# A change to a kernel

A Trainium2 kernel in raw Bass. Each change is traced through the code before it is run; then its result is given, and at the end why.

## The inputs

From the reference program:

~~~python
kernel_name = 'mk_prb_d1_jaxref_r8_c9dc63'
_drawn_inputs = setup_inputs
def setup_inputs(seed: int=0):
    np.random.seed(seed)
    _w = jnp.asarray
    def _L0_attn_setup():
        import jax, jax.numpy as jnp
        import numpy as np
        HEADS = 16
        SCALE = 8.0
        EPS = 1e-12
        def _l2norm(t):
            n = jnp.sqrt(jnp.sum(t * t, axis=-1, keepdims=True))
            return t / jnp.maximum(n, EPS)
        key = jax.random.key(seed)
        k0, k1, k2, k3, k4 = jax.random.split(key, 5)
        b, n, d = (1, 512, 128)
        w_scale = 1.0 / np.sqrt(d)
        return {'x': jax.random.normal(k0, (b, n, d), dtype=jnp.float32), 'Wq': jax.random.normal(k1, (d, d), dtype=jnp.float32) * w_scale, 'Wk': jax.random.normal(k2, (d, d), dtype=jnp.float32) * w_scale, 'Wv': jax.random.normal(k3, (d, d), dtype=jnp.float32) * w_scale, 'Wo': jax.random.normal(k4, (d, d), dtype=jnp.float32) * w_scale}
    _L0_attn_in = _L0_attn_setup()
    def _L0_ffn_setup():
        import jax, jax.numpy as jnp
        import numpy as np
        B, S, H, M, E, K = (4, 256, 128, 512, 8, 2)
        key = jax.random.key(seed)
        ks = jax.random.split(key, 6)
        x = jax.random.normal(ks[0], (B, S, H), dtype=jnp.float32)
        Wr = jax.random.normal(ks[1], (E, H), dtype=jnp.float32) * (1.0 / np.sqrt(H))
        W1 = jax.random.normal(ks[2], (E, M, H), dtype=jnp.float32) * np.sqrt(2.0 / (H + M))
        b1 = jax.random.normal(ks[3], (E, M), dtype=jnp.float32) * 1e-06
        W2 = jax.random.normal(ks[4], (E, H, M), dtype=jnp.float32) * np.sqrt(2.0 / (H + M))
        b2 = jax.random.normal(ks[5], (E, H), dtype=jnp.float32) * 1e-06
        return {'x': x, 'Wr': Wr, 'W1': W1, 'b1': b1, 'W2': W2, 'b2': b2}
    _L0_ffn_in = _L0_ffn_setup()
    _d = {'L0_attn_x': _L0_attn_in['x'], 'L0_attn_Wq': _L0_attn_in['Wq'], 'L0_attn_Wk': _L0_attn_in['Wk'], 'L0_attn_Wv': _L0_attn_in['Wv'], 'L0_attn_Wo': _L0_attn_in['Wo'], 'L0_ffn_Wr': _L0_ffn_in['Wr'], 'L0_ffn_W1': _L0_ffn_in['W1'], 'L0_ffn_b1': _L0_ffn_in['b1'], 'L0_ffn_W2': _L0_ffn_in['W2'], 'L0_ffn_b2': _L0_ffn_in['b2']}
    _x0 = _d['L0_attn_x']
    _d['L0_attn_x'] = jax.random.normal(jax.random.fold_in(jax.random.key(seed), 1), (16, 512, 128), dtype=_x0.dtype)
    del _x0
    return _d
def setup_inputs(seed=0):
    import zlib
    import numpy as np
    out = dict(_drawn_inputs(seed))
    spreads = {}
    factors = {}
    for name, (base, spread) in spreads.items():
        noise = np.random.default_rng([zlib.crc32(name.encode()), seed]).standard_normal(out[name].shape)
        drawn = base * np.exp(spread * noise) if base else spread * noise
        out[name] = jnp.asarray(drawn.astype(out[name].dtype))
    for name, factor in factors.items():
        out[name] = (out[name] * factor).astype(out[name].dtype)
    return out
~~~

## The kernel

This version passes the check below. Parts that the changes do not touch are left out, as marked.

~~~python
from contextlib import ExitStack
import concourse.bass as bass
from concourse import mybir
P = 128
ALU = mybir.AluOpType
ACT = mybir.ActivationFunctionType
AX = mybir.AxisListType
F32 = mybir.dt.float32
F16 = mybir.dt.float16
I32 = mybir.dt.int32
def build(nc, x, Wq, Wk, Wv, Wo, Wr, W1, b1, W2_, b2, out):
    NB, N, D = x.shape
    E, M, _ = W1.shape
    H, DH = 16, D // 16
    TB = N // P
    T = NB * TB
    QH, NQ = 4, H // 4
    MC = M // P
    TOPK = 2
    FJ = 2
    FT = FJ * P
    FSH = FT.bit_length() - 1
# ... lines 23 to 28 stand in the diff
    WV0, WEND = E + 2 * D, E + 3 * D
    B1C, W2C, B2C = M, M + MC, 2 * M + MC
    WX = B2C + D
    ST = 4 * TB
# ... lines 33 to 35 left out
    PARTS = [(0, 0, P, P, N - P), (0, 0, 0, 0, P), (1, 1, P, P, N - P), (3, 1, 0, 3 * P, P), (2, 4, 0, 2 * P, 2 * P)]
    KEPT = [0, 2, 1, 3, 4]
    VW = 2 * DH + 2
    with ExitStack() as ctx:
        def sb(name, shape, dt=F32):
            return ctx.enter_context(nc.sbuf_tensor(name, shape, dt))
        def sem(name):
            return ctx.enter_context(nc.semaphore(name))
        def sems(names):
            return [sem(n) for n in names.split()]
# ... lines 46 to 49 left out
        xn_rows = dram("xn_rows", [NB, N, D])
        xn_cols = dram("xn_cols", [NB, D, N])
        slot_x = dram("slot_x", [SLOTS + E * FT, D])
        slot_y = dram("slot_y", [SLOTS, D])
        identf = sb("identf", [P, P])
        identh = sb("identh", [P, P], F16)
        before = sb("before", [P, P], F16)
        ones = sb("ones", [P, P], F16)
# ... lines 58 to 65 stand in the diff
        wexp = sb("wexp", [P, E, WX])
        b1n = sb("b1n", [E * MC, P])
        acc = sb("acc", [P, T, D])
        xs = sb("xs", [P, 2, 2, TB, D])
# ... lines 70 to 75 left out
        logits = sb("logits", [P, T, E])
        norms = sb("norms", [P, T, NQK])
        totals = xs[:, 0, 0].rearrange("p t d -> p (t d)").bitcast(F16)[:, 0:T * E].rearrange("p (c n) -> p c n", n=P)
# ... lines 79 to 83 left out
        hot = sb("hot", [P, TOPK, T, E])
        both = sb("both", [P, T, E], F16)
        spent = sb("spent", [P, ST, E])
        mark = sb("mark", [P, ST, E])
        top = sb("top", [P, TOPK, ST])
# ... lines 89 to 99 stand in the diff
        xt = sb("xt", [P, N])
        rnb = sb("rnb", [P, TB, NQK])
        qn = sb("qn", [P, NQK, DH])
        dup = sb("dup", [P, TB, 2, H, 4 * DH], F16)
        qks = sb("qks", [P, 2, 2, NQ, N], F16)
# ... lines 105 to 109 left out
        on = turn[:, N:2 * N].rearrange("p (t d) -> p t d", t=TB)
        ot = turn[:, 2 * N:3 * N]
        later = turn[:, 0:T * E * T * E // P // 2].bitcast(F16).rearrange("p (c t e) -> p c t e", t=T, e=E)
        idx = sb("idx", [P, 2, TB, TOPK], I32)
        rows = sb("rows", [P, 2, TOPK, TB, D])
        mine = rows[:, 0, 1].rearrange("p t (u e) -> p (t u) e", e=E)
        place = rows[:, 1, 1].rearrange("p t (u e) -> p (t u) e", e=E)
        flat_rows = rows[:].rearrange("p a c t d -> p (a c t d)")
# ... lines 118 to 126 stand in the diff
        psum = ctx.enter_context(nc.psum_tensor("psum", [P, 8, 512], F32))
        score = [psum[:, 2 * s:2 * s + 2, :].rearrange("p a b -> p (a b)") for s in range(2)]
        ps_o, ps_pa, ps_pc = psum[:, 4, :], psum[:, 5, :], psum[:, 7, :]
        made, zero_made = sems("made zero_made")
        w_in, wv_in, acc_in, b1_in, b2_in, wn_in = sems("w_in wv_in acc_in b1_in b2_in wn_in")
        rows_out = pair("rows_out")
        xs_in, cols_out = [pair("xs_in0"), pair("xs_in1")], [pair("cols_out0"), pair("cols_out1")]
        stats, mv_ready, std_ready, rstd_ready, xn_ready = sems("stats mv_ready std_ready rstd_ready xn_ready")
        tr_done, xts_ready, joint_done, sq_ready, ss_ready = sems("tr_done xts_ready joint_done sq_ready ss_ready")
        norms_ready, zeroed, padded, halves, sel, selected = sems("norms_ready zeroed padded halves sel selected")
        wtr_done, wt_ready, btr_done, bt_ready = sems("wtr_done wt_ready btr_done bt_ready")
        r_step, counted, totals_read, placed = sems("r_step counted totals_read placed")
# ... lines 139 to 144 stand in the diff
        scored, exp_done, masked, masked2 = sems("scored exp_done masked masked2")
        v_ready, pv_done, o_evac, otr_done = sems("v_ready pv_done o_evac otr_done")
        rs_done, norm_done, ontr_done, ot_ready = sems("rs_done norm_done ontr_done ot_ready")
        outp_done, added, idx_ready, combined, stored = sems("outp_done added idx_ready combined stored")
        rows_in, moved, xg_in, y_out = pair("rows_in"), pair("moved"), pair("xg_in"), pair("y_out")
        xgtr_done, xgt_ready, w1_ready, w2_ready, hid_done = sems("xgtr_done xgt_ready w1_ready w2_ready hid_done")
        gelu_done, y_done, ys_ready = sems("gelu_done y_done ys_ready")
        block = ctx.enter_context(nc.Block())
        def some(count):
            return not isinstance(count, int) or count > 0
        def counted_by(eng, count):
            return count if isinstance(count, int) else eng.to_reg(count)
        def known(i, value):
            return isinstance(i, int) and i == value
        def at(i, n=1):
            return slice(i, i + n) if isinstance(i, int) else bass.ds(i, n)
        def batch_rows(t, b):
            return t.rearrange("b (t p) d -> p (b t) d", p=P)[:, at(TB * b, TB), :]
# ... lines 163 to 174 left out
        def attention(eng, body, between):
            for b in range(3):
                body(b, b % 2)
            with eng.Fori(1, HALF // 2 - 1) as i:
                body(2 * i + 1, 1)
                body(2 * i + 2, 0)
            body(HALF - 1, 1)
            between()
            body(HALF, 0, second=True)
            with eng.Fori(HALF // 2, NB // 2 - 2) as i:
                body(2 * i + 1, 1, second=True)
                body(2 * i + 2, 0, second=True)
            body(NB - 3, 1, second=True)
            body(NB - 2, 0, second=True)
            body(NB - 1, 1, second=True, last=True)
        def expert_tiles(eng, step):
            for k in range(4):
                step(k, k % 2)
            with eng.Fori(2, FFN_TILES // 2 - 1) as i:
                step(2 * i, 0)
                step(2 * i + 1, 1)
            for k in range(2 * (FFN_TILES // 2 - 1), FFN_TILES):
                step(k, k % 2)
        @block.sync
        def _(sp):
# ... lines 200 to 218 left out
            def step(i, par, j):
                if not known(i, 0):
                    store(i - 1, 1 - par)
                load_weights(i)
                if not (known(i, NB // 2 - 2) or known(i, NB // 2 - 1)):
                    load_x(i + 2, par)
# ... lines 225 to 240 left out
            b2_all = b2.rearrange("e d -> (e d)").rearrange("(a e d) -> a e d", a=1, e=E).broadcast_to([P, E, D])
            sp.dma_start(wexp[:, :, B2C:WX], b2_all).then_inc(b2_in, 16)
            sp.wait_ge(zero_made, 1)
            spare = slot_x.rearrange("(u p) d -> p u d", p=P)[:, TOPK * T:SLOTS // P, :]
            nothing = zeros[:].rearrange("p (a d) -> p a d", a=1).broadcast_to([P, SLOTS // P - TOPK * T, D])
            sp.dma_start(spare, nothing).then_inc(zeroed, 16)
            for s in range(2):
# ... lines 248 to 260 stand in the diff
                sp.wait_ge(made, 1)
                sp.wait_ge(dup_done, tiles)
                if some(b - 1):
                    sp.wait_ge(scored, units)
                sp.wait_ge(made, 1)
# ... lines 266 to 271 left out
            for e in range(E):
                k = sp.value_load(last_i[0:1, e:e + 1], min_val=0, max_val=FFN_TILES + E - 1)
                nothing = zeros[:].rearrange("p (a d) -> p a d", a=1).broadcast_to([P, FJ, D])
                sp.dma_start(tile_rows(slot_x, k), nothing).then_inc(padded, 16)
            def load_acc(first, tiles):
# ... lines 277 to 300 stand in the diff
                sp.dma_start(xg[:, s], tile_rows(slot_x, k)).then_inc(xg_in[s], 16)
            def store_tile(k, s):
                sp.wait_ge(ys_ready, k + 1)
# ... lines 304 to 313 stand in the diff
                        store_tile(k - 1, 1 - s)
                    if known(k, 3):
# ... lines 316 to 328 stand in the diff
            pool.memset(zeros[:], 0.0).then_inc(zero_made, 1)
            pool.memset(identf[:], 1.0)
            pool.memset(identh[:], 1.0)
            pool.memset(before[:], 1.0)
# ... lines 333 to 339 stand in the diff
                pool.affine_select(out=m[:], in_=m[:], compare_op=ALU.is_equal, fill=0.0, base=0,
                                   pattern=[[-1, P]], channel_multiplier=1)
            pool.affine_select(out=before[:], in_=before[:], compare_op=ALU.is_gt, fill=0.0, base=0,
                               pattern=[[1, P]], channel_multiplier=-1)
# ... lines 344 to 350 stand in the diff
            for c in range(T * E // P):
                same = residue[:].rearrange("p (a e) -> p a e", a=1).broadcast_to([P, T, E])
                ins = pool.affine_select(out=later[:, c], in_=same, compare_op=ALU.is_gt, fill=0.0, base=-P * c,
                                         pattern=[[E, T], [1, E]], channel_multiplier=-1)
            ins.then_inc(later_ready, 1)
            def sum_squares(i):
                for s in range(2):
                    b = 2 * i + s
                    src = sq[:, s].rearrange("p t (h d) -> p t h d", d=DH)
                    count = counted_by(pool, TB * (b + 1))
                    pool.wait_ge(made, 1)
                    pool.wait_ge(sq_ready, count)
                    if some(b):
                        count = counted_by(pool, b)
                        pool.wait_ge(ss_ready, count)
                    pool.tensor_tensor(half_sums, src[:, :, :, 0:4], src[:, :, :, 4:8], ALU.add).then_inc(halves, 1)
# ... lines 367 to 372 left out
                    pool.tensor_tensor(sums[:, s], quarter_sums[:, :, :, 0], quarter_sums[:, :, :, 1], ALU.add)\
                        .then_inc(ss_ready, 1)
            def step(i, par, j):
                if not known(i, 0):
# ... lines 377 to 406 stand in the diff
                pool.wait_ge(exp_done, count)
            def mask_inner(n, w, u):
                exps_done(UN * n + u + 1)
                p = prob[:, w % 2, KEPT[u], :].rearrange("p (r a c) -> p r a c", r=2, c=P)[:, :, 0:2]
                pool.affine_select(out=p, in_=p, compare_op=ALU.is_ge, fill=0.0, base=0,
                                   pattern=[[0, 2], [0, 2], [1, P]], channel_multiplier=-1).then_inc(masked, 1)
            def mask_first(n, w):
                exps_done(UN * n + 3)
                p = prob[:, w % 2, 0:2, :].rearrange("p u (r c) -> p (u r) c", r=2)[:, :, 0:P]
                pool.affine_select(out=p, in_=p, compare_op=ALU.is_ge, fill=0.0, base=0,
                                   pattern=[[0, QH], [1, P]], channel_multiplier=-1).then_inc(masked, 1)
            def body(b, par, second=False, last=False):
                if known(b, HALF):
                    for s in range(2):
                        pool.wait_ge(y_out[s], 16 * ((FFN_TILES + 1 - s) // 2))
                for w in range(NQ):
                    n = NQ * b + w
                    for half in range(2):
# ... lines 425 to 428 left out
                            mask_inner(n, w, 3)
                        slot = 2 * w + half
# ... lines 431 to 442 stand in the diff
                for s in range(2):
                    act.wait_ge(mv_ready, 2 * i + s + 1)
# ... lines 445 to 459 left out
            def step(i, par, j):
                for s in range(2):
                    act.wait_ge(tr_done, 2 * i + s + 1)
                    if some(16 * j):
                        act.wait_ge(cols_out[par][s], 16 * j)
                        act.wait_ge(joint_done, TB * (2 * i + s - 3))
                    act.copy(xts[:, par, s], psum[:, s, :]).then_inc(xts_ready, 1)
                if not known(i, 0):
                    squares(i - 1, 0)
                if not known(i, NB // 2 - 1):
                    deviation(i + 1)
                if not known(i, 0):
                    squares(i - 1, 1)
                if not (known(i, 0) or known(i, 1)):
                    roots(i - 2)
                for k in range(2):
                    act.wait_ge(wtr_done, 2 * i + k + 1)
                    w = wexp[:, at(i), k * W2C:k * W2C + M]
                    act.copy(w, psum[:, 6 + k, :].rearrange("p (a m) -> p a m", a=1)).then_inc(wt_ready, 1)
# ... lines 479 to 510 left out
            def between():
                copy_o(2 * HALF - 1)
                act.wait_ge(selected, T // ST)
                act.activation(gapx[:, 0, :], gap[:], ACT.Exp).then_inc(gap_exp, 1)
                expert_tiles(act, gelus)
# ... lines 516 to 518 left out
        def _(pe):
# ... lines 520 to 529 left out
            def step(i, par, j):
                for s in range(2):
                    pe.wait_ge(xn_ready, 2 * i + s + 1)
                    if some(2 * i + s - 1):
                        pe.wait_ge(xts_ready, 2 * i + s - 1)
                    for t in range(TB):
                        mm = pe.transpose(psum[:, s, t * P:(t + 1) * P], xns[:, s, t, :], identf[:])
                    mm.then_inc(tr_done, 1)
                if known(i, 1):
                    pe.wait_ge(w_in, 48)
                if not known(i, 0):
                    joint(i - 1, 1 - par)
                pe.wait_ge(wn_in, 32 * (i + 1))
                if some(2 * i):
                    pe.wait_ge(wt_ready, 2 * i)
                for c in range(MC):
                    mm = pe.transpose(psum[:, 6, c * P:(c + 1) * P], w1n[:, c, :], identf[:])
                mm.then_inc(wtr_done, 1)
                for c in range(MC):
                    mm = pe.transpose(psum[:, 7, c * P:(c + 1) * P], w2n[:, c * P:(c + 1) * P], identf[:])
                mm.then_inc(wtr_done, 1)
# ... lines 551 to 614 left out
            def turn_on(b):
                pe.wait_ge(norm_done, 2 * (b + 1))
                for t in range(TB):
                    mm = pe.transpose(ps_pc[:, t * P:(t + 1) * P], on[:, t, :], identf[:])
                mm.then_inc(ontr_done, 1)
            def out_project(b, projected):
                pe.wait_ge(ot_ready, b + 1)
                pe.wait_ge(proj_evac, projected)
                for t in range(TB):
                    mm = pe.matmul(ps_pa[:, t * D:(t + 1) * D], ot[:, t * P:(t + 1) * P], wo[:],
                                   start=True, stop=True)
                mm.then_inc(outp_done, 1)
# ... lines 627 to 631 left out
            pe.wait_ge(sq_ready, T)
# ... lines 633 to 637 left out
            pe.wait_ge(selected, T // ST)
            flat_both = both[:].rearrange("p t e -> p (t e)")
            for c in range(T * E // P):
                mm = pe.matmul(ps_o[:, c * P:(c + 1) * P], flat_both[:, c * P:(c + 1) * P], ones[:],
                               start=True, stop=True)
            mm.then_inc(counted, 1)
# ... lines 644 to 650 stand in the diff
                mm = pe.matmul(ps_pc, totals[:, c, :], later[:, c].rearrange("p t e -> p (t e)"),
                               start=False, stop=(c == T * E // P - 1))
            mm.then_inc(placed, 1)
            pe.wait_ge(bt_ready, 1)
            pe.wait_ge(v_ready, 1)
            def body(b, par, second=False, last=False):
                if known(b, HALF):
                    pe.wait_ge(gelu_done, MC * FFN_TILES)
                    pe.wait_ge(ys_ready, FFN_TILES)
                for w in range(NQ):
# ... lines 661 to 663 left out
                    if w == 1 and not known(b, 0):
# ... lines 665 to 667 left out
                    elif w == 3:
                        if some(2 * b):
# ... lines 670 to 676 stand in the diff
                            pe.wait_ge(v_ready, b + 1)
                            if known(b, 0):
# ... lines 679 to 736 left out
                def step(k, s):
                    if not isinstance(k, int) or k + 1 < FFN_TILES:
                        turn_x(k + 1, 1 - s)
                    hidden(k, s)
                    if not known(k, 0):
                        outputs(k - 1, 1 - s)
# ... lines 743 to 752 left out
        def _(dve):
# ... lines 754 to 821 left out
            def step(i, par, j):
                normalise(i, par)
                if not known(i, NB // 2 - 1):
                    statistics(i + 1, 1 - par, j + par)
                if known(i, 3):
                    dve.wait_ge(made, 3)
                if par == 1 and not known(i, 1):
                    select(j - 1, 0)
                if par == 0 and not (known(i, 0) or known(i, 2)):
                    select(j - 2, 1)
# ... lines 832 to 839 left out
            def next_step():
                nonlocal steps
                steps += 1
                return steps
            def prepare(b, t):
# ... lines 845 to 876 left out
                dve.tensor_tensor(k_to[:, :, 1, :, :], k32, k_to[:, :, 0, :, :], ALU.subtract).then_inc(dup_done, 1)
# ... lines 878 to 886 left out
            for c in range(TOPK):
                select(T // ST - 1, c)
# ... lines 889 to 892 left out
            dve.tensor_copy(totals.rearrange("p c n -> p (c n)"), ps_o).then_inc(totals_read, 1)
            for t in range(2, TB):
# ... lines 895 to 935 stand in the diff
                with nc.allow_low_precision(reason="one number that isn't zero, and whole"):
                    dve.tensor_reduce(slots[:, :, c], mine, AX.X, ALU.add).then_inc(r_step, 1)
                dve.wait_ge(r_step, next_step())
# ... lines 939 to 952 stand in the diff
                dve.tensor_tensor(p, p, causal[:].rearrange("p (a c) -> p a c", a=1).broadcast_to([P, QH, P]), ALU.mult)\
                    .then_inc(masked2, 1)
            def divide(k, half):
                dve.wait_ge(otr_done, k + 1)
                o = ps_pc.rearrange("p (t c x) -> p t c x", t=TB, c=QH)
# ... lines 958 to 962 left out
                dve.tensor_tensor(to, o[:, :, :, 0:VW].rearrange("p t c (j y) -> p t c j y", j=2)[:, :, :, :, 0:DH],
                                  rs[:].rearrange("p t c (j a) -> p t c j a", a=1).broadcast_to([P, TB, QH, 2, DH]),
                                  ALU.mult).then_inc(norm_done, 1)
            def add_attention(b, combines):
                dve.wait_ge(outp_done, b + 1)
                if some(combines):
                    dve.wait_ge(combined, combines)
                if known(b, 0):
# ... lines 971 to 990 stand in the diff
                        mask2(n - 1, (w - 1) % NQ)
                    if w == 0:
                        if not known(b, 0):
                            copy_v(b)
                        if not last:
                            prepare(b + 1, 0)
                            prepare(b + 1, 1)
                    elif w == 1:
                        if not known(b, 0):
                            divide(2 * b - 1, 1)
                        if not known(b, 0):
# ... lines 1002 to 1004 left out
                            dve.tensor_copy(ot, ps_pc).then_inc(ot_ready, 1)
                        if not last:
                            prepare(b + 1, 2)
                    elif w == 2:
                        if not last:
                            prepare(b + 1, 3)
                    else:
                        if some(b):
# ... lines 1013 to 1021 stand in the diff
                dve.tensor_scalar(gapx[:, 1], gapx[:, 0], 1.0, None, ALU.add).then_inc(r_step, 1)
                dve.wait_ge(r_step, next_step())
                dve.reciprocal(gate[:, 0], gapx[:, 1]).then_inc(r_step, 1)
                dve.wait_ge(r_step, next_step())
                dve.tensor_tensor(gate[:, 1], gate[:, 0], gapx[:, 0], ALU.mult).then_inc(r_step, 1)
                dve.wait_ge(r_step, next_step())
# ... lines 1028 to 1030 left out
                dve.wait_ge(pv_done, NQ * HALF - 1)
                def copy_w1(k, s):
# ... lines 1033 to 1036 left out
                    dve.tensor_copy(ws[:, s:s + 1, 0:W2C], wexp[:, at(e), 0:W2C]).then_inc(w1_ready, 1)
# ... lines 1038 to 1043 left out
                def copy_x(k, s):
# ... lines 1045 to 1047 left out
                    dve.tensor_copy(xgt[:, s, :], psum[:, 4 + s, 0:FT]).then_inc(xgt_ready, 1)
                def copy_y(k, s):
                    dve.wait_ge(y_done, k + 1)
                    if some(8 * (k - s)):
                        dve.wait_ge(y_out[s], 8 * (k - s))
# ... lines 1053 to 1058 left out
                def step(k, s):
                    more = not isinstance(k, int) or k + 1 < FFN_TILES
                    if more:
                        e = copy_w1(k + 1, 1 - s)
                        copy_x(k + 1, 1 - s)
                    if not known(k, 0):
# ... lines 1065 to 1082 stand in the diff
    import numpy as _np
    import concourse.bacc as _bacc
    from concourse.bass_utils import run_bass_kernel_spmd as _run
# ... lines 1086 to 1096 left out
~~~

## The check

Each version is built for the chip and then run in the instruction-level simulator with its race detector on. The run must end, and the outputs must be finite and agree with the reference within bounds. A version can fail by a data race, a semaphore race, a deadlock, NaN or inf, wrong values, a read of memory that it has not written, or a refusal by the build. The simulator fills memory that was never written with NaN and refuses most reads of bytes that still belong to an earlier tile.

## Change 1, to the kernel above

~~~diff
--- before.py
+++ after.py
@@ -23,6 +23,10 @@
     FFN_TILES = (TOPK * NB * N + E * (FT - 1)) // FT
     SLOTS = FFN_TILES * FT
     HALF = NB // 2
+    EARLY = (TOPK * HALF * N - E * (FT - 1) + FT - 1) // FT
+    COVER = (TOPK * HALF * N + E * (FT - 1)) // FT
+    BACK0 = COVER + 7
+    MOVES = TB * TOPK
     SCALE, NORM_EPS, LN_EPS = 8.0, 1e-12, 1e-5
     UP = 64.0
     NQK = 2 * H
@@ -58,8 +62,7 @@
         causal = sb("causal", [P, P])
         zeros = sb("zeros", [P, D])
         back = sb("back", [P, E])
-        starts = sb("starts", [P, FFN_TILES])
-        consti = sb("consti", [P, E + FFN_TILES], I32)
+        consti = sb("consti", [P, E + 1], I32)
         residue = sb("residue", [P, E], F16)
         wall = sb("wall", [P, WEND])
         wo = sb("wo", [P, D])
@@ -89,11 +92,20 @@
         rank = sb("rank", [P, TOPK, ST])
         gap = sb("gap", [P, T])
         gapx = sb("gapx", [P, 2, T])
-        cnt = sb("cnt", [P, 5, 2 * E])
-        cnti = sb("cnti", [P, 2, E], I32)
+        cnt = sb("cnt", [P, 5, 3, 2 * E])
+        cnti = sb("cnti", [P, 3, E], I32)
+        counts = sb("counts", [P, 2, E])
+        upto = sb("upto", [P, 4, E])
+        ends = sb("ends", [P, 3, E])
+        begins = sb("begins", [P, 3, E])
+        jumps = sb("jumps", [P, 2, E])
+        tile_at = sb("tile_at", [P, 1])
+        weight = sb("weight", [P, 3 * E])
+        past = sb("past", [P, 3 * E])
+        expert = sb("expert", [P, 1])
+        pick = sb("pick", [P, P], F16)
         slots = sb("slots", [P, T, TOPK], I32)
         gate = sb("gate", [P, TOPK, T])
-        tile_f = sb("tile_f", [P, 2, FFN_TILES])
         tile_i = sb("tile_i", [P, FFN_TILES], I32)
         lastf = sb("lastf", [P, 4, E])
         last_i = sb("last_i", [P, E], I32)
@@ -118,9 +130,10 @@
         half_sums = flat_rows[:, 0:512].rearrange("p (t h d) -> p t h d", t=TB, h=NQK)
         quarter_sums = flat_rows[:, 512:768].rearrange("p (t h d) -> p t h d", t=TB, h=NQK)
         sums = flat_rows[:, 1024:1280].rearrange("p (s t h) -> p s t h", s=2, t=TB)
-        xg = flat_rows[:, 0:2 * FT].rearrange("p (s j d) -> p s j d", s=2, j=FJ)
-        xgt = flat_rows[:, 2 * FT:4 * FT].rearrange("p (s n) -> p s n", s=2)
-        ys = flat_rows[:, 4 * FT:6 * FT].rearrange("p (s j d) -> p s j d", s=2, j=FJ)
+        flat_xs = xs[:].rearrange("p a s t d -> p (a s t d)")
+        xg = flat_xs[:, 0:2 * FT].rearrange("p (s j d) -> p s j d", s=2, j=FJ)
+        xgt = flat_xs[:, 2 * FT:4 * FT].rearrange("p (s n) -> p s n", s=2)
+        ys = flat_xs[:, 4 * FT:6 * FT].rearrange("p (s j d) -> p s j d", s=2, j=FJ)
         hs = flat_prob[:, 0:2 * MC * FT].rearrange("p (s c n) -> p s c n", s=2, c=MC)
         ws = flat_prob[:, 2 * MC * FT:2 * MC * FT + 2 * WX].rearrange("p (s w) -> p s w", s=2)
         assert 2 * MC * FT + 2 * WX <= UN * UW and D == P and NB * TB * E == 512
@@ -139,6 +152,7 @@
         lasts_ready, routed = sems("lasts_ready routed")
         residue_ready, later_ready = sems("residue_ready later_ready")
         gap_exp, = sems("gap_exp")
+        pick_ready, picked, plan_ready = sems("pick_ready picked plan_ready")
         xt_in, proj_done, rn_done, qn_done, proj_evac = sems("xt_in proj_done rn_done qn_done proj_evac")
         hi_done, dup_done = sems("hi_done dup_done")
         qk_turned = [sem(f"qk_turned{t}") for t in range(TB)]
@@ -248,13 +262,13 @@
                 for par in range(2):
                     sp.wait_ge(cols_out[par][s], 16 * (NB // 4))
                 sp.wait_ge(rows_out[s], 16 * (NB // 2))
-            def load_rows(b, j):
-                if some(16 * TB * TOPK * b):
-                    sp.wait_ge(moved[j], 16 * TB * TOPK * b)
-                sp.dma_start(rows[:, j, 0], batch_rows(xn_rows, 2 * b + j)).then_inc(rows_in[j], 16)
+            def load_rows(m, j):
+                if some(8 * MOVES * (m - j)):
+                    sp.wait_ge(moved[j], 8 * MOVES * (m - j))
+                sp.dma_start(rows[:, j, 0], batch_rows(xn_rows, m)).then_inc(rows_in[j], 16)
             sp.wait_ge(norms_ready, NB)
             load_rows(0, 0)
-            load_rows(0, 1)
+            load_rows(1, 1)
             load_xt(1)
             def turn_qk(b, t, par):
                 tiles, units = counted_by(sp, TB * b + t + 1), counted_by(sp, UN * NQ * (b - 1))
@@ -277,24 +291,27 @@
                 acc_rows = x.rearrange("b (t p) d -> p (b t) d", p=P)
                 sp.dma_start(acc[:, first:first + tiles, :], acc_rows[:, first:first + tiles, :]).then_inc(acc_in, 16)
             load_acc(0, T // 2)
+            def store_out(m):
+                sp.wait_ge(added, m + 1)
+                sp.dma_start(batch_rows(out, m), acc[:, at(TB * m, TB), :]).then_inc(stored, 16)
             def body(b, par, second=False, last=False):
-                if second and not known(b, HALF):
-                    count = counted_by(sp, 2 * TB * TOPK * (b - HALF))
-                    sp.wait_ge(made, 1)
-                    sp.wait_ge(combined, count)
-                    sp.wait_ge(added, b - 1)
-                    k = 2 * (b - HALF - 1)
-                    sp.dma_start(batch_rows(out, k), acc[:, at(TB * k, TB), :]).then_inc(stored, 16)
-                    sp.dma_start(batch_rows(out, k + 1), acc[:, at(TB * (k + 1), TB), :]).then_inc(stored, 16)
                 if not last:
                     for t in range(TB):
                         turn_qk(b + 1, t, 1 - par)
                 if not (last or known(b, HALF - 1)):
                     if not known(b, NB - 2):
                         load_xt(b + 2)
-                    if not second:
-                        load_rows(b + 1, 0)
-                        load_rows(b + 1, 1)
+                if not second:
+                    if not known(b, 0):
+                        load_rows(b + 1, 1 - par)
+                else:
+                    if not known(b, HALF):
+                        count = counted_by(sp, MOVES * (b - 1))
+                        sp.wait_ge(made, 1)
+                        sp.wait_ge(combined, count)
+                        store_out(b - HALF - 1)
+                        if not known(b, HALF + 1):
+                            store_out(b - 2)
             def load_tile(k, s):
                 if some(k - 1):
                     sp.wait_ge(xgtr_done, k - 1)
@@ -304,10 +321,14 @@
                 sp.dma_start(tile_rows(slot_y, k), ys[:, s]).then_inc(y_out[s], 16)
             def between():
                 for j in range(2):
-                    sp.wait_ge(moved[j], 16 * TB * TOPK * HALF)
+                    sp.wait_ge(moved[j], 8 * MOVES * HALF)
                 for k in range(3):
                     load_tile(k, k % 2)
+                load_rows(HALF + 1, 1)
                 def step(k, s):
+                    if isinstance(k, int) and k + 3 == EARLY:
+                        for j in range(2):
+                            sp.wait_ge(moved[j], 8 * MOVES * NB)
                     if not isinstance(k, int) or k + 3 < FFN_TILES:
                         load_tile(k + 3, 1 - s)
                     if not known(k, 0):
@@ -316,13 +337,21 @@
                         load_xt(HALF + 1)
                     if isinstance(k, int) and k < 4:
                         load_acc(T // 2 + T // 8 * k, T // 8)
-                expert_tiles(sp, step)
+                    if isinstance(k, int) and k % 3 == 1 and HALF + 1 + k // 3 < NB and k > 3:
+                        load_rows(HALF + 1 + k // 3, (HALF + 1 + k // 3) % 2)
+                for k in range(2 * ((EARLY - 1) // 2)):
+                    step(k, k % 2)
+                with sp.Fori((EARLY - 1) // 2, FFN_TILES // 2 - 1) as i:
+                    step(2 * i, 0)
+                    step(2 * i + 1, 1)
+                for k in range(2 * (FFN_TILES // 2 - 1), FFN_TILES):
+                    step(k, k % 2)
                 store_tile(FFN_TILES - 1, (FFN_TILES - 1) % 2)
             attention(sp, body, between)
-            sp.wait_ge(combined, 2 * TB * TOPK * (NB - HALF))
-            sp.wait_ge(added, NB)
-            for k in (NB - 2, NB - 1):
-                sp.dma_start(batch_rows(out, k), acc[:, at(TB * k, TB), :]).then_inc(stored, 16)
+            sp.wait_ge(combined, MOVES * NB)
+            store_out(HALF - 1)
+            store_out(NB - 2)
+            store_out(NB - 1)
             sp.wait_ge(stored, 16 * NB)
         @block.gpsimd
         def _(pool):
@@ -333,7 +362,9 @@
             pool.memset(causal[:], 1.0)
             pool.memset(v[:], 0.0)
             pool.iota(consti[:, 0:E], pattern=[[-1, E]], base=E, channel_multiplier=0)
-            pool.iota(consti[:, E:], pattern=[[FT, FFN_TILES]], base=0, channel_multiplier=0)
+            pool.iota(consti[:, E:], pattern=[[1, 1]], base=0, channel_multiplier=FT)
+            pool.memset(upto[:], 0.0)
+            pool.memset(weight[:], 1.0)
             pool.memset(ones[:], 1.0).then_inc(made, 1)
             pool.wait_ge(made, 1)
             for m in (identf, identh):
@@ -344,7 +375,10 @@
             pool.affine_select(out=causal[:], in_=causal[:], compare_op=ALU.is_ge, fill=0.0, base=0,
                                pattern=[[1, P]], channel_multiplier=-1).then_inc(made, 1)
             pool.tensor_copy(back[:], consti[:, 0:E])
-            pool.tensor_copy(starts[:], consti[:, E:])
+            pool.tensor_copy(tile_at[:], consti[:, E:])
+            pool.memset(weight[:, E - 1:E], 1.0 - E)
+            pool.memset(weight[:, 2 * E - 1:2 * E], 1.0 - E)
+            pool.memset(weight[:, 3 * E - 1:3 * E], 0.0)
             pool.memset(v[:, :, DH:DH + 1], 1.0)
             pool.memset(cnt[:], 0.0).then_inc(made, 1)
             pool.wait_ge(residue_ready, 2)
@@ -377,30 +411,31 @@
                     sum_squares(i - 1)
             stage_a(pool, step)
             sum_squares(NB // 2 - 1)
-            def move(b, j, t, second):
-                if t == 0:
-                    if some(16 * TB * TOPK * b):
-                        pool.wait_ge(moved[j], 16 * TB * TOPK * b)
-                    k = 2 * (b - HALF) + j if second else 2 * b + j
-                    pool.tensor_copy(idx[:, j], slots[:, at(TB * k, TB), :]).then_inc(idx_ready, 1)
-                    count = counted_by(pool, 2 * b + j + 1)
+            def move(m, j, o, back, early=False):
+                if o == 0:
+                    before_it = 8 * MOVES * ((NB + m if back else m) - j)
+                    if some(before_it):
+                        pool.wait_ge(moved[j], before_it)
+                    pool.tensor_copy(idx[:, j], slots[:, at(TB * m, TB), :]).then_inc(idx_ready, 1)
+                    count = counted_by(pool, (NB + m if back else m) + 1)
                     pool.wait_ge(made, 1)
                     pool.wait_ge(idx_ready, count)
-                    if second:
-                        count = counted_by(pool, 2 * TB * TOPK * (b - HALF) + (j - 1) * TB * TOPK)
+                    if back:
+                        count = counted_by(pool, MOVES * (m - 1))
                         pool.wait_ge(made, 1)
                         if some(count):
                             pool.wait_ge(combined, count)
                     else:
-                        count = counted_by(pool, 16 * (b + 1))
+                        count = counted_by(pool, 8 * (m - j) + 16)
                         pool.wait_ge(made, 1)
                         pool.wait_ge(rows_in[j], count)
-                for c in range(TOPK):
-                    where = bass.IndirectOffsetOnAxis(ap=idx[:, j, t, c:c + 1], axis=0)
-                    if second:
-                        pool.indirect_dma_start(rows[:, j, c, t, :], None, slot_y, where).then_inc(moved[j], 16)
-                    else:
-                        pool.indirect_dma_start(slot_x, where, rows[:, j, 0, t, :], None).then_inc(moved[j], 16)
+                t, c = o // TOPK, o % TOPK
+                done = slot_y[0:COVER * FT, :] if early else slot_y
+                where = bass.IndirectOffsetOnAxis(ap=idx[:, j, t, c:c + 1], axis=0)
+                if back:
+                    pool.indirect_dma_start(rows[:, j, c, t, :], None, done, where).then_inc(moved[j], 16)
+                else:
+                    pool.indirect_dma_start(slot_x, where, rows[:, j, 0, t, :], None).then_inc(moved[j], 16)
             def exps_done(count):
                 count = counted_by(pool, count)
                 pool.wait_ge(made, 1)
@@ -431,12 +466,28 @@
                         if known(b, 0) and slot == 3:
                             pool.wait_ge(routed, 1)
                             pool.wait_ge(padded, 16 * E)
-                        order = [0], [1, 2], [3], [4], [5], [6, 7], [], []
+                        order = [0], [1], [2], [3], [4], [5], [6], [7]
                         if known(b, 0):
                             order = [], [], [], [0, 1], [2, 3], [4, 5], [6], [7]
-                        for k in order[slot]:
-                            move(b, k // TB, k % TB, second)
-            attention(pool, body, lambda: None)
+                        if last:
+                            order = [0, 1], [2, 3], [4, 5], [6, 7], [], [], [], []
+                        for o in order[slot]:
+                            move(b, par, o, second)
+            def between():
+                with pool.Fori(HALF // 2, NB // 2) as i:
+                    for j in range(2):
+                        for o in range(MOVES):
+                            move(2 * i + j, j, o, False)
+                for s in range(2):
+                    pool.wait_ge(y_out[s], 16 * ((COVER + 1 - s) // 2))
+                for j in range(2):
+                    for o in range(MOVES):
+                        move(j, j, o, True, early=True)
+                with pool.Fori(1, HALF // 2) as i:
+                    for j in range(2):
+                        for o in range(MOVES):
+                            move(2 * i + j, j, o, True, early=True)
+            attention(pool, body, between)
         @block.scalar
         def _(act):
             def deviation(i):
@@ -644,7 +695,10 @@
             pe.wait_ge(totals_read, 1)
             pe.wait_ge(later_ready, 1)
             for c in range(T * E // P):
-                mm = pe.matmul(ps_o[:, 0:E], totals[:, c, :], residue[:], start=(c == 0), stop=(c == T * E // P - 1))
+                mm = pe.matmul(ps_o[:, E:2 * E], totals[:, c, :], residue[:], start=(c == 0), stop=(c == T * E // P - 1))
+            for c in range(T * E // P // 2):
+                mm = pe.matmul(ps_o[:, 0:E], totals[:, c, :], residue[:], start=(c == 0),
+                               stop=(c == T * E // P // 2 - 1))
             mm.then_inc(counted, 1)
             pe.matmul(ps_pc, before[:], flat_both, start=True, stop=False)
             for c in range(T * E // P):
@@ -670,7 +724,13 @@
                             pe.wait_ge(norm_done, 2 * b)
                         if some(b):
                             pe.wait_ge(ot_ready, b)
+                        else:
+                            pe.wait_ge(plan_ready, 1)
                         turn_o(2 * b)
+                    if known(b, 0) and w == 1:
+                        pe.wait_ge(pick_ready, 1)
+                        pe.matmul(ps_pc[:, 0:FFN_TILES], pick[:], identh[:, 0:FFN_TILES], start=True, stop=True)\
+                            .then_inc(picked, 1)
                     scores(b, par, w, 1)
                     if weighs:
                         if w == 1:
@@ -895,41 +955,56 @@
                 prepare(0, t)
             copy_v(0)
             dve.wait_ge(counted, 2)
-            rows_of = cnt[:, 0, 0:E]
-            dve.tensor_copy(rows_of, ps_o[:, 0:E]).then_inc(r_step, 1)
-            dve.wait_ge(r_step, next_step())
-            dve.tensor_scalar(cnti[:, 0], rows_of, float(FT - 1), None, ALU.add).then_inc(r_step, 1)
-            dve.wait_ge(r_step, next_step())
-            dve.tensor_scalar(cnti[:, 1], cnti[:, 0], FSH, FSH, ALU.logical_shift_right, ALU.logical_shift_left)\
-                .then_inc(r_step, 1)
-            dve.wait_ge(r_step, next_step())
-            dve.tensor_copy(cnt[:, 1, E:], cnti[:, 1]).then_inc(r_step, 1)
-            dve.wait_ge(r_step, next_step())
+            def stepped(ins):
+                ins.then_inc(r_step, 1)
+                dve.wait_ge(r_step, next_step())
+            stepped(dve.tensor_copy(counts[:], ps_o[:, 0:2 * E].rearrange("p (c e) -> p c e", c=2)))
+            dve.tensor_copy(cnti[:, 0], counts[:, 0])
+            stepped(dve.tensor_scalar(cnti[:, 1:3], counts[:], float(FT - 1), None, ALU.add))
+            stepped(dve.tensor_scalar(cnti[:], cnti[:], FSH, FSH, ALU.logical_shift_right, ALU.logical_shift_left))
+            stepped(dve.tensor_copy(upto[:, 1:4], cnti[:]))
+            sizes = cnt[:, 1, :, E:]
+            stepped(dve.tensor_tensor(sizes, upto[:, 1:4], upto[:, 0:3], ALU.subtract))
             level, shift = 1, 1
             while shift < E:
-                dve.tensor_tensor(cnt[:, level + 1, E:], cnt[:, level, E:], cnt[:, level, E - shift:2 * E - shift],
-                                  ALU.add).then_inc(r_step, 1)
-                dve.wait_ge(r_step, next_step())
+                stepped(dve.tensor_tensor(cnt[:, level + 1, :, E:], cnt[:, level, :, E:],
+                                          cnt[:, level, :, E - shift:2 * E - shift], ALU.add))
                 level, shift = level + 1, 2 * shift
-            ends = cnt[:, level, E:]
-            dve.tensor_tensor(cnt[:, 0, E:], ends, cnt[:, 1, E:], ALU.subtract).then_inc(r_step, 1)
-            dve.wait_ge(r_step, next_step())
-            dve.tensor_scalar(lastf[:, 0], ends, 1.0 / FT, -1.0, ALU.mult, ALU.add).then_inc(r_step, 1)
-            dve.tensor_scalar(lastf[:, 1], rows_of, 0.0, None, ALU.is_gt).then_inc(r_step, 1)
-            dve.wait_ge(r_step, next_step())
-            dve.tensor_tensor(lastf[:, 2], lastf[:, 0], back[:], ALU.add).then_inc(r_step, 1)
-            next_step()
-            dve.wait_ge(r_step, next_step())
-            dve.scalar_tensor_tensor(out=lastf[:, 3], in0=lastf[:, 2], scalar=-float(FFN_TILES + E), in1=lastf[:, 1],
-                                     op0=ALU.add, op1=ALU.mult).then_inc(r_step, 1)
-            dve.wait_ge(r_step, next_step())
+            running = cnt[:, level, :, E:]
+            whole, part = running[:, 0, E - 1:E], running[:, 1, E - 1:E]
+            dve.tensor_copy(ends[:, 0], running[:, 0])
+            dve.tensor_scalar(ends[:, 1], running[:, 1], whole, None, ALU.add)
+            stepped(dve.tensor_scalar(ends[:, 2], running[:, 2], whole, part, ALU.add, ALU.add))
+            dve.tensor_tensor(begins[:], ends[:], sizes, ALU.subtract)
+            dve.tensor_scalar(lastf[:, 1], counts[:, 1], 0.0, None, ALU.is_gt)
+            dve.tensor_scalar(mark[:, 0, :], sizes[:, 1], 0.0, None, ALU.is_gt)
+            dve.tensor_scalar(mark[:, 1, :], sizes[:, 2], 0.0, None, ALU.is_gt)
+            stepped(dve.tensor_tensor(lastf[:, 0], ends[:, 1], ends[:, 0], ALU.subtract))
+            dve.tensor_tensor(begins[:], begins[:], upto[:, 0:3], ALU.subtract)
+            stepped(dve.tensor_tensor(lastf[:, 0], lastf[:, 0], mark[:, 0, :], ALU.mult))
+            dve.tensor_tensor(jumps[:], begins[:, 1:3], begins[:, 0:2], ALU.subtract)
+            stepped(dve.tensor_tensor(lastf[:, 0], lastf[:, 0], ends[:, 0], ALU.add))
+            stepped(dve.tensor_tensor(lastf[:, 2], ends[:, 2], lastf[:, 0], ALU.subtract))
+            stepped(dve.tensor_tensor(lastf[:, 2], lastf[:, 2], mark[:, 1, :], ALU.mult))
+            stepped(dve.tensor_tensor(lastf[:, 0], lastf[:, 0], lastf[:, 2], ALU.add))
+            stepped(dve.tensor_scalar(lastf[:, 0], lastf[:, 0], 1.0 / FT, -1.0, ALU.mult, ALU.add))
+            stepped(dve.tensor_tensor(lastf[:, 2], lastf[:, 0], back[:], ALU.add))
+            stepped(dve.scalar_tensor_tensor(out=lastf[:, 3], in0=lastf[:, 2], scalar=-float(FFN_TILES + E),
+                                             in1=lastf[:, 1], op0=ALU.add, op1=ALU.mult))
             dve.scalar_tensor_tensor(out=last_i[:], in0=lastf[:, 3], scalar=float(FFN_TILES + E), in1=back[:],
                                      op0=ALU.add, op1=ALU.subtract).then_inc(lasts_ready, 1)
             dve.wait_ge(placed, 1)
             dve.wait_ge(norms_ready, NB)
-            base = cnt[:, 0:1, E:].broadcast_to([P, T, E])
-            dve.tensor_tensor(place, ps_pc.rearrange("p (t e) -> p t e", e=E), base, ALU.add).then_inc(r_step, 1)
-            dve.wait_ge(r_step, next_step())
+            for h in range(2):
+                some_tiles = slice(h * T // 2, (h + 1) * T // 2)
+                ranks = ps_pc.rearrange("p (t e) -> p t e", e=E)[:, some_tiles, :]
+                def of_half(ap):
+                    return ap[:, h:h + 1, :].broadcast_to([P, T // 2, E])
+                dve.tensor_tensor(logits[:, some_tiles, :], ranks, of_half(upto[:, 1:3]), ALU.is_ge)
+                stepped(dve.tensor_tensor(place[:, some_tiles, :], ranks, of_half(begins), ALU.add))
+                stepped(dve.tensor_tensor(logits[:, some_tiles, :], logits[:, some_tiles, :], of_half(jumps), ALU.mult))
+                stepped(dve.tensor_tensor(place[:, some_tiles, :], place[:, some_tiles, :], logits[:, some_tiles, :],
+                                          ALU.add))
             for c in range(TOPK):
                 dve.tensor_tensor(mine, hot[:, c], place, ALU.mult).then_inc(r_step, 1)
                 dve.wait_ge(r_step, next_step())
@@ -939,14 +1014,13 @@
             dve.memset(ps_o, 0.0).then_inc(r_step, 1)
             dve.wait_ge(r_step, next_step())
             dve.sem_inc(routed, 1)
-            dve.tensor_scalar(tile_f[:, 0], starts[:], ends[:, 0:1], None, ALU.is_ge).then_inc(r_step, 1)
-            dve.wait_ge(r_step, next_step())
-            for e in range(1, E - 1):
-                dve.scalar_tensor_tensor(out=tile_f[:, e % 2], in0=starts[:], scalar=ends[:, e:e + 1],
-                                         in1=tile_f[:, (e - 1) % 2], op0=ALU.is_ge, op1=ALU.add).then_inc(r_step, 1)
-                dve.wait_ge(r_step, next_step())
-            dve.tensor_copy(tile_i[:], tile_f[:, (E - 2) % 2]).then_inc(r_step, 1)
-            dve.wait_ge(r_step, next_step())
+            stepped(dve.tensor_scalar(past[:], ends[:].rearrange("p c e -> p (c e)"), tile_at[:], None, ALU.is_le))
+            stepped(dve.tensor_tensor(past[:], past[:], weight[:], ALU.mult))
+            stepped(dve.tensor_reduce(expert[:], past[:], AX.X, ALU.add))
+            dve.tensor_scalar(pick[:], ones[:], expert[:], None, ALU.mult).then_inc(pick_ready, 1)
+            def write_plan():
+                dve.wait_ge(picked, 1)
+                dve.tensor_copy(tile_i[:], ps_pc[:, 0:FFN_TILES]).then_inc(plan_ready, 1)
             def mask2(n, q):
                 dve.wait_ge(exp_done, UN * (n + 1))
                 p = prob[:, q % 2, QH, :].rearrange("p (g c) -> p g c", g=QH)[:, :, 0:P]
@@ -971,20 +1045,22 @@
                     dve.wait_ge(acc_in, 16)
                 a = acc[:, at(TB * b, TB), :]
                 dve.tensor_tensor(a, ps_pa.rearrange("p (t d) -> p t d", t=TB), a, ALU.add).then_inc(added, 1)
-            def combine(b, j, adds):
-                k = 2 * (b - HALF) + j
-                dve.wait_ge(moved[j], 16 * TB * TOPK * (b + 1))
-                dve.wait_ge(added, adds)
-                for c in range(TOPK):
-                    if some(TB * TOPK * k + TB * c):
-                        dve.wait_ge(combined, TB * TOPK * k + TB * c)
-                    for t in range(TB):
-                        a = acc[:, at(TB * k + t), :]
-                        r = rows[:, j, c, t:t + 1, :]
-                        dve.scalar_tensor_tensor(out=a, in0=r, scalar=gate[:, c, at(TB * k + t)], in1=a,
-                                                 op0=ALU.mult, op1=ALU.add).then_inc(combined, 1)
+            def combine(m, j, part):
+                for o in part:
+                    c, t = o // TB, o % TB
+                    if o == part[0]:
+                        count = counted_by(dve, 8 * MOVES * (NB + m - j) + 16 * MOVES)
+                        dve.wait_ge(made, 1)
+                        dve.wait_ge(moved[j], count)
+                    if c:
+                        count = counted_by(dve, MOVES * m + o - TB + 1)
+                        dve.wait_ge(made, 1)
+                        dve.wait_ge(combined, count)
+                    a = acc[:, at(TB * m + t), :]
+                    r = rows[:, j, c, t:t + 1, :]
+                    dve.scalar_tensor_tensor(out=a, in0=r, scalar=gate[:, c, at(TB * m + t)], in1=a,
+                                             op0=ALU.mult, op1=ALU.add).then_inc(combined, 1)
             def body(b, par, second=False, last=False):
-                each = TB * TOPK
                 for w in range(NQ):
                     n = NQ * b + w
                     if not (w == 0 and (known(b, 0) or known(b, HALF))):
@@ -1013,9 +1089,13 @@
                             dve.wait_ge(ontr_done, b)
                         divide(2 * b, 0)
                         if not known(b, 0):
-                            add_attention(b - 1, each * (2 * (b - HALF) + 1) if second else 0)
-                    if second and w >= 2 and not (last and w == 3):
-                        combine(b, w - 2, b - 1 if w == 2 else b)
+                            add_attention(b - 1, MOVES * b if second else 0)
+                    if second and not known(b, HALF) and w in (1, 2):
+                        combine(b - 1, 1 - par, range(MOVES // 2 * (w - 1), MOVES // 2 * w))
+                    if last and w == 3:
+                        combine(b, par, range(MOVES))
+                    if known(b, 0) and w == 1:
+                        write_plan()
             def between():
                 mask2(NQ * HALF - 1, NQ - 1)
                 dve.wait_ge(gap_exp, 1)
@@ -1065,18 +1145,28 @@
                         copy_y(k - 1, 1 - s)
                     if more:
                         copy_w2(k + 1, 1 - s, e)
-                expert_tiles(dve, step)
+                for k in range(4):
+                    step(k, k % 2)
+                with dve.Fori(2, BACK0 // 2) as i:
+                    step(2 * i, 0)
+                    step(2 * i + 1, 1)
+                dve.wait_ge(added, HALF - 1)
+                with dve.Fori(0, HALF // 2) as i:
+                    for h in range(6):
+                        step(BACK0 + 6 * i + h, h % 2)
+                        combine(2 * i + h // 3, h // 3, [(0, 1, 2), (3, 4, 5), (6, 7)][h % 3])
+                for k in range(BACK0 + 3 * HALF, FFN_TILES):
+                    step(k, k % 2)
                 copy_y(FFN_TILES - 1, (FFN_TILES - 1) % 2)
                 dve.wait_ge(acc_in, 16 * 5)
             attention(dve, body, between)
             n = NQ * NB
             mask2(n - 1, NQ - 1)
-            combine(NB - 1, 1, NB - 1)
             divide(2 * NB - 1, 1)
             dve.wait_ge(ontr_done, NB)
             dve.wait_ge(outp_done, NB - 1)
             dve.tensor_copy(ot, ps_pc).then_inc(ot_ready, 1)
-            add_attention(NB - 1, 2 * TB * TOPK * HALF)
+            add_attention(NB - 1, MOVES * NB)
 _INS = ["L0_attn_x", "L0_attn_Wq", "L0_attn_Wk", "L0_attn_Wv", "L0_attn_Wo", "L0_ffn_Wr", "L0_ffn_W1", "L0_ffn_b1",
         "L0_ffn_W2", "L0_ffn_b2"]
 def kernel(**inputs):
~~~

### Trace

**Step 1. Hunks in order.**
- Constants EARLY, COVER, BACK0, MOVES.
- SBUF: `starts` and `tile_f` go; `consti` shrinks; `cnt` and `cnti` grow; `counts`, `upto`, `ends`, `begins`, `jumps`, `tile_at`, `weight`, `past`, `expert`, `pick` are new.
- `xg`, `xgt`, `ys` move from `rows` to `xs`.
- Semaphores `pick_ready`, `picked`, `plan_ready`.
- SP: `load_rows` per batch, per-batch stores, a wait at EARLY, loads inside the expert loop.
- Pool: iota and memsets; `move` per offset; second-half scatters and first-half gathers inside `between`.
- PE: two count groups in bank 4, a plan matmul in bank 7.
- DVE: three-region plan, `write_plan`, `combine` by parts, a split expert loop.

**Step 2. Constants.** NB=16, N=512, TB=4, T=64, E=8, FT=256. FFN_TILES = 18424//256 = 71. EARLY = 6407//256 = 25, COVER = 10232//256 = 39, BACK0 = 46, MOVES = 8. Net SBUF growth is about half a KiB per partition.

**Step 3. Does the slot map hold?** `counts[:,0]` is the first half (chunks c=0,1 of four, so t<32), `counts[:,1]` the total. After the shifts `upto` is 0, floor(half), ceil(half), ceil(total). Sizes are the differences, scanned through cnt levels 1 to 4, with zero lower columns from `pool.memset(cnt[:], 0.0)`. `ends` adds `whole`, then `part`. With half=300, total=600, upto is 0,256,512,768. Rank 280 (h=0) passes upto[1] and jumps to region 1; rank 400 (h=1) stays in region 1; rank 520 jumps to region 2. `begins` has upto subtracted, so rank+begins lands. With half=512 region 1 is empty, and every second-half rank is >= upto[2]. The map is right.

**Step 4. Which tile is padded?** `lastf[:,0]` picks ends[1] if sizes[1]>0, then ends[2] if sizes[2]>0. The result over FT, less 1, is the expert's last tile; a zero count gives 71+e, inside `slot_x`. Every other tile of that expert is full.

**Step 5. The expert of a tile.** `past` is ends<=256p in partition p. Weights are 1 except 1-8=-7 at the end of regions 0 and 1, and 0 at the end of region 2. A passed region sums to 0; a tile past everything gives 7. `pick` holds expert[k] along row k, so `pick.T @ identh[:,0:71]` gives expert[n] on all partitions. Small integers are exact in F16.

**Step 6. DVE hazards in the plan.** Could an unstepped write be read stale? The copy to `cnti[:,0]` is followed by an incrementing instruction that is waited on before the shift reads it. `ends[:,0:2]`, `begins`, `jumps` and the first `logits` write likewise have a later stepped DVE instruction before their use. The Trainium skill's Vector page says one intervening op or the semaphore removes the stale read. `upto`, `weight` and `tile_at` come from Pool before made=3, which DVE waits on at `known(i, 3)`. Each `ranks` read has one PSUM operand. `logits` is reused after selection; its other readers are not printed.

**Step 7. PSUM.** The second group's start clears bank 4's bits after the first group ended. The skill's PSUM page says only bits are cleared, not data, so columns 8:16 remain readable. In bank 7 the pick matmul waits `pick_ready`, after DVE's rank reads. `turn_o(0)` waits `plan_ready`, after the copy to `tile_i`. DVE later reads `tile_i` without waiting `plan_ready`; PE's wait, then `otr_done`, which `divide(0, 0)` awaits, orders it.

**Step 8. Can plan_ready deadlock?** PE at b=0, w=1 waits `pick_ready`, which DVE reaches before body 0 from PE's preamble. DVE's `write_plan` follows `prepare(1,2)`; PE needs it only at w=3. The PE projection placements are left out; nothing printed forms a cycle.

**Step 9. Loads and scatters.** SP loads 0 and 1, then b=1..7 load 2..8, `between` loads 9, and k=4,7,10,13,16,19 load 10..15; k=22 gives 16 and is refused. For m=8, `rows_in` needs 8*8+16=80, five loads. `moved` before m=8 is 512, four batches of 128. The k=22 wait is 1024, all eight batches per parity. Scatter of 8..15 depends on loads issued by k=19, before that wait, so no cycle. Each parity's next batch follows the previous full count, so increments do not mix.

**Step 10. Reading tiles during scatters.** SP loads tiles 0..24 while Pool scatters batches 8..15 into `slot_x`. Do the rows meet? Region 0 has at least 8192-2040=6152 slots and is a multiple of 256, hence at least 25 tiles, holding only first-half rows, complete after `moved` 512. Second-half rows start in region 1. Tile 25 is loaded at k=22 after all scatters. The actual bytes are disjoint. The destination AP is the whole `slot_x`, though, so a detector that counts a scatter as its whole AP would object. The kernel's own eight unordered scatters per batch share that AP, which does not settle a read from another queue.

**Step 11. Early gathers.** First-half rows end below ceil sums, at most 39 tiles. The waits are 16*20 and 16*19, tiles 0..38, and `copy_y` keeps one store per parity in flight. The source is cut to `slot_y[0:COVER*FT, :]`, disjoint from later stores.

**Step 12. DVE loop.** 4 steps, 4..45, then 46..69 with combines, then 70. `combine(0)` waits moved[0] 1024+128; the gather needs tile 38, stored well before. Gather m waits combined 8(m-1), so m=2 needs batch 0. Offsets 4..7 wait 8m+o-3, the c=0 write to the same acc tile. Batch 7 is combined before its attention; `add_attention(7, 64)` orders it.

**Step 13. Second half.** b=9: combine(8,0) in w=1,2, then add waits 72. The last body combines 14 and 15; the tail waits 128. Pool's move(b) waits 8(b-1), freeing its `rows` slot. Stores: b=9..15 store 0..6, b=10..15 store 8..13, then 7,14,15: sixteen. Store 8 waits combined 72 and added 9.

**Step 14. Aliases.** `xs` has 2048 words; the new views use 0:1536. `totals` is read by PE before `placed`, then `routed`, then `moved`, before SP writes `xg`. `mine` and `place` are finished before `routed`. Some alias lines are left out.

**Step 15. Weighing.** Counts, regions and waits agree. The riskiest new access is the load of tiles 0..24 beside second-half scatters, closed by `if isinstance(k, int) and k + 3 == EARLY:` together with the region bound. A conservative race report there is the main remaining doubt. The forecast is a pass.

Verdict before the run: it passes the check (chance of passing: 69 in 100).

### Result

The version failed with a semaphore race.

~~~text
SemaphoreRace: SP (I-10208) waits for semaphore $177 stored >= 256, which can be met by SP (I-961) (incremented it to 176), SP (I-963) (incremented it to 192), SP (I-967) (incremented it to 208), SP (I-969) (incremented it to 224), SP (I-972) (incremented it to 240), SP (I-974) (incremented it to 256) and also by SP (I-963) (incremented it to 192), SP (I-967) (incremented it to 208), SP (I-969) (incremented it to 224), SP (I-972) (incremented it to 240), SP (I-974) (incremented it to 256), SP (I-976) (incremented it to 272): on hardware the wait may pass after either.
~~~

## Trying a fix

The message names 17 increments of `stored`, the last being I-976 to 272, where `sp.wait_ge(stored, 16 * NB)` counts 16. `attention` emits bodies 9 to 12 inside `eng.Fori`, where `b` is no integer, so `known(b, HALF + 1)` is false and the added guard never skips `store_out(b - 2)` at b=9. Batch 7 is stored there, and again by `store_out(HALF - 1)`. Bodies 9 to 15 make 14 stores (I-961 and I-963 are body 14's, I-967 and I-969 body 15's), and the tail makes three: I-972, I-974, I-976. A total of 256 can therefore omit a store. A clean repair stores each batch once. Dropping the tail copy suits: at b=9 SP already waits for `combined` 64 and `added` 8, which complete batch 7. Waiting for 272 would keep two writes of the same rows.

~~~diff
--- before.py
+++ after.py
@@ -311,6 +311,5 @@
                         sp.wait_ge(combined, count)
                         store_out(b - HALF - 1)
-                        if not known(b, HALF + 1):
-                            store_out(b - 2)
+                        store_out(b - 2)
             def load_tile(k, s):
                 if some(k - 1):
@@ -350,5 +349,4 @@
             attention(sp, body, between)
             sp.wait_ge(combined, MOVES * NB)
-            store_out(HALF - 1)
             store_out(NB - 2)
             store_out(NB - 1)
~~~

Bodies 9 to 15 store 0 to 6 and 7 to 13, and the tail stores 14 and 15: sixteen increments, 256, all needed by the final wait. Removing the ineffective guard changes no emitted instruction, and the waits for batch 7 match its last accumulations, so no new deadlock is expected. The doubt left is a hidden second fault, chiefly a data race between tile loads and second-half scatters that name all of `slot_x`. A pass is more likely than not. Chance of passing: 77 in 100.

The patched version passed the check.

The pass bears out that sixteen stores match the wait for 256, and the check reported no second fault; the patched version was not run on a chip. "The message names 17 increments" is false: it names seven instructions, and 17 follows from 272 / 16. Dropping the tail's `store_out(HALF - 1)` cures the fault; removing the guard changes no emitted instruction. Nothing of the change is given up, and no order is added.

## Why change 1 failed

An increment that a wait for at least a count does not count is safe when it is ordered after the wait or after the counted ones, and it races when it is ordered after neither and can fill the count in place of a counted one. The store that exceeded the count was ordered after neither. The Trainium skill's DMA page likewise says that DMAs in flight on one semaphore can fill each other's count.

Before the change, each body from 9 to 15 issued two stores whose only guard compared `b` with HALF, which does arrive as an int, and the tail added NB - 2 and NB - 1: sixteen.

A chip could pass the wait early. The repeated store writes the same bytes, but whether the outputs could be read before the last store lands is not settled by the printed code (not run).

The trace in hindsight. Step 13 went wrong: "b=9..15 store 0..6, b=10..15 store 8..13, then 7,14,15: sixteen." It took the guard's test as true at b = 9 without asking whether b is a Python int there. In the second half the printed `attention` passes ints only for HALF and the last three bodies; 9 to 12 come from the `Fori` with i = 4 and 5. Counting the stores with the guard inactive there would have shown the mismatch with `16 * NB`. Step 15's "Counts, regions and waits agree" is false for the same reason.

Step 10's suspected conflict between tile loads and scatters, the main doubt in step 15, was not reported; the patched version keeps those lines and passes.

To carry over. When a change guards an index with a helper that is true only for Python ints, check whether that index is reached inside a runtime loop, and count the increments with the guard inactive there against the exact final wait.
